# A change to a kernel

A Trainium2 kernel in raw Bass for eight cores. Each change is traced through the code before it is run; then its result is given, and at the end why.

## The inputs

From the reference program:

~~~python
kernel_name = 'mk_seq_postln_d1_jaxref_1024_ce3937'
def setup_inputs(seed: int = 0):
    np.random.seed(seed)
    _w = jnp.asarray
    def _L0_attn_setup():
        import jax, jax.numpy as jnp
        import numpy as np
        HEADS = 16
        NUM_CHUNKS = 8
        key = jax.random.key(seed)
        ks = jax.random.split(key, 6)
        B, T, C = (4, 4096, 1024)
        s = 1.0 / np.sqrt(C)
        x = jax.random.normal(ks[0], (B, T, C), jnp.float32)
        Wqkv = jax.random.normal(ks[1], (3 * C, C), jnp.float32) * s
        Wout = jax.random.normal(ks[2], (C, C), jnp.float32) * s
        bout = jnp.zeros((C,), jnp.float32)
        Wl1 = jax.random.normal(ks[3], (64, 1), jnp.float32)
        bl1 = jnp.zeros((64,), jnp.float32)
        Wl2 = jax.random.normal(ks[4], (HEADS, 64), jnp.float32) * 0.125
        bl2 = jnp.zeros((HEADS,), jnp.float32)
        return dict(x=x, Wqkv=Wqkv, Wout=Wout, bout=bout, Wl1=Wl1, bl1=bl1, Wl2=Wl2, bl2=bl2)
    _L0_attn_in = _L0_attn_setup()
    def _L0_ffn_setup():
        import jax, jax.numpy as jnp
        import numpy as np
        E = 8
        key = jax.random.key(seed)
        k0, k1, k2, k3 = jax.random.split(key, 4)
        B, S, H, F = (4, 4096, 1024, 4096)
        x = jax.random.normal(k0, (B, S, H), jnp.float32)
        Wr = jax.random.normal(k1, (E, H), jnp.float32) * 0.02
        W1 = jax.random.normal(k2, (E, H, F), jnp.float32) * 0.02
        b1 = jnp.zeros((E, F), jnp.float32)
        W2 = jax.random.normal(k3, (E, F, H), jnp.float32) * 0.02
        b2 = jnp.zeros((E, H), jnp.float32)
        return {'x': x, 'Wr': Wr, 'W1': W1, 'b1': b1, 'W2': W2, 'b2': b2}
    _L0_ffn_in = _L0_ffn_setup()
    _d = {
        "L0_attn_x": _L0_attn_in["x"],
        "L0_attn_Wqkv": _L0_attn_in["Wqkv"],
        "L0_attn_Wout": _L0_attn_in["Wout"],
        "L0_attn_bout": _L0_attn_in["bout"],
        "L0_attn_Wl1": _L0_attn_in["Wl1"],
        "L0_attn_bl1": _L0_attn_in["bl1"],
        "L0_attn_Wl2": _L0_attn_in["Wl2"],
        "L0_attn_bl2": _L0_attn_in["bl2"],
        "L0_ffn_Wr": _L0_ffn_in["Wr"],
        "L0_ffn_W1": _L0_ffn_in["W1"],
        "L0_ffn_b1": _L0_ffn_in["b1"],
        "L0_ffn_W2": _L0_ffn_in["W2"],
        "L0_ffn_b2": _L0_ffn_in["b2"],
    }
    _x0 = _d["L0_attn_x"]
    _d["L0_attn_x"] = jax.random.normal(jax.random.fold_in(jax.random.key(seed), 1), (8, 2048, 1024), dtype=_x0.dtype)
    del _x0
    return _d
~~~

## The kernel

This version passes the check below.

~~~python
import numpy as np
import ml_dtypes
import concourse.bass as bass
import concourse.mybir as mybir
from concourse.bass_utils import run_bass_kernel_spmd
F32 = mybir.dt.float32
BF16 = mybir.dt.bfloat16
I32 = mybir.dt.int32
AF = mybir.ActivationFunctionType
ALU = mybir.AluOpType
AX = mybir.AxisListType
T = 2048
C = 1024
H = 16
FF = 4096
NE = 8
EPS = 1e-5
MAGIC = 0x5F1FFFF9
K1 = 0.703952253
K2 = 2.38924456
NP = 32
NU = 64
NT = 16
HS = 70
SEM_NAMES = (
    "cst", "lc", "c_id", "bout_in", "b2_in", "pos", "iota", "logpos", "h1", "small",
    "lam_mm", "lam", "lam0", "lsplit", "c_sel",
    "tr_mm", "tr_out", "b6_mm", "b6_out", "b7_mm", "b7_out", "sc_mm", "av_mm", "av_out",
    "mx", "ex", "rc", "psc", "xb", "bn", "mv", "lnv", "rs", "nw", "nrm", "nrmb",
    "h_mm", "gelu", "y_mm", "z2", "rt_mm", "rt_sb", "rtt_mm", "rsm", "rex", "p7", "nmr",
    "x1id", "xb2", "bn2", "mv2", "lnv2", "rs2", "nrm2",
) + tuple(f"wq{j}" for j in range(8)) + tuple(f"wk{j}" for j in range(8)) \
  + tuple(f"wv{n}" for n in range(4)) + tuple(f"wo{n}" for n in range(4)) \
  + tuple(f"xt{b}{n}" for b in range(2) for n in range(4)) \
  + tuple(f"lam_in{i}" for i in range(4)) \
  + tuple(f"xr_in{i}" for i in range(6)) + tuple(f"z_st{i}" for i in range(6)) \
  + tuple(f"w1img{i}" for i in range(4)) + tuple(f"w2img{i}" for i in range(8)) \
  + tuple(f"w1_in{i}" for i in range(4)) + tuple(f"w2_in{i}" for i in range(8)) \
  + tuple(f"x1_in{i}" for i in range(2)) + tuple(f"out{i}" for i in range(4))
WO_HS = [23 + 2 * w for w in range(16)] + [57, 59, 61, 63, 64, 65, 66, 67]
WO_BY_HS = {i: w for w, i in enumerate(WO_HS)}
LN1_HS = [WO_HS[2 * t + 1] + 1 for t in range(12)]
LN1_BY_HS = {i: t for t, i in enumerate(LN1_HS)}
Z1_STEP = {(i + 1) // 2: t for t, i in enumerate(LN1_HS[:11])}
X1_BY_HS = {i + 2: t for t, i in enumerate(LN1_HS[:11])}
SLOT = [(t + 2) % 6 for t in range(NT)]
TURN = [SLOT[:t].count(SLOT[t]) for t in range(NT)]
def x_chunk_at(i):
    s, r = divmod(i - 2, 16)
    return (s + 1, r // 2) if 1 <= s <= 2 and r in (0, 2, 4, 6) else None
TR_USERS = []
B6_USERS = []
B7_USERS = []
for i in range(HS):
    g, odd = divmod(i, 2)
    if i >= 6:
        TR_USERS.append(("t", i - 6))
    if not odd:
        if g < NP:
            B6_USERS.append(("q", g))
            B7_USERS += [("l", g), ("k", g)]
    else:
        if g == 0:
            B6_USERS.append(("v", 0))
        if g + 1 < NP:
            B6_USERS.append(("v", g + 1))
    if i in WO_BY_HS:
        B7_USERS.append(("wo", WO_BY_HS[i]))
    if i in X1_BY_HS:
        TR_USERS.append(("x1", X1_BY_HS[i]))
B7_USERS += [("wo", w) for w in range(24, 32)]
TR_USERS += [("x1", t) for t in range(11, 16)]
TR_AT = {b: n + 1 for n, b in enumerate(TR_USERS)}
B6_AT = {b: n + 1 for n, b in enumerate(B6_USERS)}
B7_AT = {b: n + 1 for n, b in enumerate(B7_USERS)}
def build_nc():
    nc = bass.Bass("TRN2", target_bir_lowering=False, dynamic_dma_scratch_size=16384)
    x_d = nc.dram_tensor("x", [T, C], F32, kind="ExternalInput")
    xt_d = nc.dram_tensor("xt", [4, 128, 4096], F32, kind="ExternalInput")
    wqk_d = nc.dram_tensor("wqk", [16, 128, 1024], F32, kind="ExternalInput")
    wv_d = nc.dram_tensor("wv", [4, 128, 2048], F32, kind="ExternalInput")
    wo_d = nc.dram_tensor("wo", [4, 128, 2048], F32, kind="ExternalInput")
    bout_d = nc.dram_tensor("bout", [C], F32, kind="ExternalInput")
    cst_d = nc.dram_tensor("cst", [128, 160], F32, kind="ExternalInput")
    lc_d = nc.dram_tensor("lc", [128, 88], F32, kind="ExternalInput")
    w1_d = nc.dram_tensor("w1", [C, FF], F32, kind="ExternalInput")
    w2_d = nc.dram_tensor("w2", [FF, C], F32, kind="ExternalInput")
    b2_d = nc.dram_tensor("b2", [C], F32, kind="ExternalInput")
    out_d = nc.dram_tensor("out", [T, C], F32, kind="ExternalOutput")
    w1img_d = nc.dram_tensor("w1img", [128, 32768], BF16, kind="Internal")
    w2img_d = nc.dram_tensor("w2img", [128, 32768], BF16, kind="Internal")
    z1_d = nc.dram_tensor("z1d", [T, C], F32, kind="Internal")
    sel_np = np.zeros((64, 8, 2, 64), dtype=ml_dtypes.bfloat16)
    for j in range(48):
        sel_np[j, (j % 16) // 2, j % 2, :] = 1.0
    sel_d = nc.inline_tensor(sel_np.reshape(64, 1024), name="csel")
    ident_bf_d = nc.inline_tensor(np.eye(128, dtype=ml_dtypes.bfloat16), name="cidbf")
    A = nc.alloc_sbuf_tensor
    at = nc.alloc_sbuf_tensor_at
    identbf = A("identbf", [128, 128], BF16)
    cst = A("cst_sb", [128, 160], F32)
    wrT = A("wrT", [128, 64], BF16)
    mv = A("mv", [128, 32], F32)
    rstd = A("rstd", [128, 16], F32)
    nmr = A("nmr", [128, 16], F32)
    p7 = A("p7", [128, 16], F32)
    bns = A("bns", [128, 24], F32)
    mv2 = A("mv2", [128, 4], F32)
    rs2 = A("rs2", [128, 2], F32)
    lnt = A("lnt", [128, 4], F32)
    posb = A("posb", [128, 8], F32)
    nm = A("nm", [128, 8], F32)
    sm = A("sm", [128, 8], F32)
    rr = A("rr", [128, 8], F32)
    rst = A("rst", [128, 48], F32)
    lsc = A("lsc", [128, 512], F32)
    x1T = A("x1T", [128, 16384], BF16)
    w1f = A("w1f", [128, 8192], BF16)
    wqkvT = A("wqkvT", [128, 24576], BF16)
    hT = A("hT", [128, 16384], BF16)
    w2sb = A("w2sb", [128, 32768], BF16)
    bbc = A("bbc", [128, 1024], F32)
    xres = A("xres", [128, 2048], F32)
    a_x1T = nc.lookup_mloc(x1T).addr
    a_w1f = nc.lookup_mloc(w1f).addr
    a_wq = nc.lookup_mloc(wqkvT).addr
    a_h = nc.lookup_mloc(hT).addr
    a_w2 = nc.lookup_mloc(w2sb).addr
    w1r = at("w1r", [128, 24576], BF16, offset=a_wq)
    xT = at("xT", [128, 8192], BF16, offset=a_h)
    qT = at("qT", [128, 2048], BF16, offset=a_h + 16384)
    kT = at("kT", [128, 2048], BF16, offset=a_h + 20480)
    vtok = at("vtok", [128, 4096], BF16, offset=a_h + 24576)
    pex = at("pex", [128, 4096], BF16, offset=a_w2)
    pts = at("pts", [128, 2048], BF16, offset=a_w2 + 8192)
    lams = at("lams", [128, 1024], F32, offset=a_w2 + 12288)
    lamq = at("lamq", [64, 2048], BF16, offset=a_w2 + 20480)
    sel = at("sel", [64, 1024], BF16, offset=a_w2 + 24576)
    x1bf = at("x1bf", [128, 2048], BF16, offset=a_w2 + 28672)
    woT = at("woT", [128, 8192], BF16, offset=a_w2 + 32768)
    aoT = at("aoT", [128, 8192], BF16, offset=a_w2 + 49152)
    xring = at("xring", [128, 4096], F32, offset=a_w1f)
    h1 = at("h1", [64, 2048], F32, offset=a_x1T)
    lamrow = at("lamrow", [16, 2048], F32, offset=a_x1T + 8192)
    iota = at("iota_sb", [64, 512], F32, offset=a_x1T + 16384)
    lc = at("lc_sb", [128, 88], F32, offset=a_x1T + 18432)
    lhi = at("lhi", [16, 2048], BF16, offset=a_x1T + 20480)
    lmid = at("lmid", [16, 2048], BF16, offset=a_x1T + 24576)
    llo = at("llo", [16, 2048], BF16, offset=a_x1T + 28672)
    wl1col, bl1col, bl2col = lc[0:64, 16:17], lc[0:64, 17:18], lc[0:16, 18:19]
    identf = cst[:, 32:160]
    sc_ps = nc.alloc_psum_tensor("sc_ps", [128, 2048], F32)
    tr_ps = nc.alloc_psum_tensor("tr_ps", [128, 1024], BF16)
    av_ps = nc.alloc_psum_tensor("av_ps", [128, 512], F32)
    b6_ps = nc.alloc_psum_tensor("b6_ps", [128, 512], F32)
    b7_ps = nc.alloc_psum_tensor("b7_ps", [128, 512], F32)
    y_ps = (tr_ps[:, :].bitcast(F32), av_ps[:, :], b6_ps[:, :], b7_ps[:, :])
    sem = {s: nc.alloc_semaphore(name=s) for s in SEM_NAMES}
    def ap(t, row, np_, p0, c0, *dims):
        return bass.AP(t, p0 * row + c0, [[row, np_], *[list(d) for d in dims]])
    def xa(t, jh=None):
        buf, o = (xring, SLOT[t] * 1024) if SLOT[t] < 4 else (xres, (SLOT[t] - 4) * 1024)
        if jh is None:
            return buf[:, o:o + 1024]
        return buf[:, o + jh * 512:o + jh * 512 + 512]
    def xf(t, jh=None):
        o = (t % 2) * 1024
        if jh is None:
            return xres[:, o:o + 1024]
        return xres[:, o + jh * 512:o + jh * 512 + 512]
    def rows(d, t):
        return bass.AP(d, t * 128 * 1024, [[1024, 128], [1, 1024]])
    def w1_at(f, cc):
        fb, f8 = divmod(f, 8)
        if fb == 3:
            return w1f[:, cc * 1024 + f8 * 128:cc * 1024 + f8 * 128 + 128]
        o = fb * 8192 + cc * 1024 + f8 * 128
        return w1r[:, o:o + 128]
    W2_PLACE = (0, 1, 2, 4, 5, 6, 7, 3)
    def w2_at(f, jh):
        o = W2_PLACE[f // 4] * 4096 + (f % 4) * 1024 + jh * 512
        return w2sb[:, o:o + 512]
    def sync_program(e):
        e.dma_start(cst[:, :], cst_d.ap()).then_inc(sem["cst"], 16)
        e.dma_start(identbf[:, :], ident_bf_d.ap()).then_inc(sem["c_id"], 16)
        e.dma_start(sel[:, :], sel_d.ap()).then_inc(sem["c_sel"], 16)
        e.wait_ge(sem["lam0"], 1)
        for s in range(4):
            e.wait_ge(sem["lsplit"], 4 * s + 4)
            for n, part in enumerate((lhi, lmid, llo)):
                e.dma_start(ap(lamq, 2048, 16, 16 * n, s * 512, (1, 512)),
                            ap(part, 2048, 16, 0, s * 512, (1, 512))).then_inc(sem[f"lam_in{s}"], 16)
        e.dma_start(bbc[:, :], bass.AP(bout_d, 0, [[0, 128], [1, 1024]])).then_inc(sem["bout_in"], 16)
        for step in range(36):
            if 5 <= step < 11:
                e.wait_ge(sem["b7_out"], B7_AT[("k", step)])
                xa_load(e, step - 5)
            if step in Z1_STEP:
                z1_store(e, Z1_STEP[step])
            if step - 3 in Z1_STEP and Z1_STEP[step - 3] + 6 < NT:
                xa_load(e, Z1_STEP[step - 3] + 6)
            if step == 31:
                e.wait_ge(sem["b6_mm"], B6_AT[("v", 31)])
                e.wait_ge(sem["b7_mm"], B7_AT[("k", 31)])
                for fb in range(3):
                    e.wait_ge(sem[f"w1img{fb}"], 128)
                    e.dma_start(w1r[:, fb * 8192:fb * 8192 + 8192],
                                bass.AP(w1img_d, fb * 8192, [[32768, 128], [1, 8192]])).then_inc(sem[f"w1_in{fb}"], 16)
        for t in range(11, 14):
            z1_store(e, t)
        e.wait_ge(sem["nrmb"], 2)
        for t in range(10, 14):
            e.wait_ge(sem[f"z_st{SLOT[t]}"], 16 * (TURN[t] + 1))
        e.wait_ge(sem["w1img3"], 128)
        e.dma_start(w1f[:, :], bass.AP(w1img_d, 3 * 8192, [[32768, 128], [1, 8192]])).then_inc(sem["w1_in3"], 16)
        z1_store(e, 14)
        e.wait_ge(sem["b7_mm"], B7_AT[("wo", 31)])
        for n in range(3, 7):
            w2_load(e, n)
        z1_store(e, 15)
        e.wait_ge(sem["xb"], 16)
        e.dma_start(bbc[:, :], bass.AP(b2_d, 0, [[0, 128], [1, 1024]])).then_inc(sem["b2_in"], 16)
        e.wait_ge(sem["tr_mm"], TR_AT[("x1", 15)])
        w2_load(e, 7)
        for t in range(2):
            e.wait_ge(sem["nrmb"], 3 + t)
            e.wait_ge(sem[f"z_st{SLOT[14 + t]}"], 16 * (TURN[14 + t] + 1))
            e.dma_start(xf(t), rows(z1_d, t)).then_inc(sem[f"x1_in{t}"], 16)
        for t in range(NT):
            for jh in range(2):
                e.wait_ge(sem["nrm2"], 2 * t + jh + 1)
                e.dma_start(bass.AP(out_d, t * 128 * 1024 + jh * 512, [[1024, 128], [1, 512]]),
                            xf(t, jh)).then_inc(sem[f"out{2 * (t % 2) + jh}"], 16)
            if t + 2 < NT:
                e.wait_ge(sem[f"out{2 * (t % 2)}"], 16 * (t // 2 + 1))
                e.wait_ge(sem[f"out{2 * (t % 2) + 1}"], 16 * (t // 2 + 1))
                e.dma_start(xf(t), rows(z1_d, t + 2)).then_inc(sem[f"x1_in{t % 2}"], 16)
        for n in range(4):
            e.wait_ge(sem[f"out{n}"], 128)
        e.nop()
    def z1_store(e, t):
        e.wait_ge(sem["b7_out"], B7_AT[("wo", 2 * t + 1)])
        e.dma_start(rows(z1_d, t), xa(t)).then_inc(sem[f"z_st{SLOT[t]}"], 16)
    def xa_load(e, t):
        if t >= 6:
            e.wait_ge(sem["nrm"], t - 5)
            e.wait_ge(sem[f"z_st{SLOT[t]}"], 16 * TURN[t])
        e.dma_start(xa(t), rows(x_d, t)).then_inc(sem[f"xr_in{SLOT[t]}"], 16)
    def w2_load(e, n):
        e.wait_ge(sem[f"w2img{n}"], 64)
        e.dma_start(w2sb[:, W2_PLACE[n] * 4096:W2_PLACE[n] * 4096 + 4096],
                    bass.AP(w2img_d, n * 4096, [[32768, 128], [1, 4096]])).then_inc(sem[f"w2_in{n}"], 16)
    def xt_load(e, s, n):
        o = (s % 2) * 4096 + n * 1024
        e.dma_start(xT[:, o:o + 1024], bass.AP(xt_d, s * 128 * 4096 + n * 1024, [[4096, 128], [1, 1024]])).then_inc(
            sem[f"xt{s % 2}{n}"], 16)
    def wq_load(e, j):
        e.dma_start(wqkvT[:, j * 1024:j * 1024 + 1024], bass.AP(wqk_d, j * 128 * 1024, [[1024, 128], [1, 1024]])).then_inc(
            sem[f"wq{j}"], 16)
    def wk_load(e, j):
        e.dma_start(wqkvT[:, (8 + j) * 1024:(8 + j) * 1024 + 1024],
                    bass.AP(wqk_d, (8 + j) * 128 * 1024, [[1024, 128], [1, 1024]])).then_inc(sem[f"wk{j}"], 16)
    def wv_load(e, n):
        e.dma_start(wqkvT[:, 16384 + n * 2048:16384 + n * 2048 + 2048],
                    bass.AP(wv_d, n * 128 * 2048, [[2048, 128], [1, 2048]])).then_inc(sem[f"wv{n}"], 16)
    def wo_load(e, n):
        e.dma_start(woT[:, n * 2048:n * 2048 + 2048],
                    bass.AP(wo_d, n * 128 * 2048, [[2048, 128], [1, 2048]])).then_inc(sem[f"wo{n}"], 16)
    def gpsimd_program(e):
        wq_load(e, 0)
        e.iota(iota[:, :], [[1, 512]], base=0, channel_multiplier=0,
               allow_small_or_imprecise_dtypes=True).then_inc(sem["iota"], 1)
        for n in range(4):
            xt_load(e, 0, n)
        wk_load(e, 0)
        wv_load(e, 0)
        wq_load(e, 1)
        wk_load(e, 1)
        wv_load(e, 1)
        for j in range(2, 4):
            wq_load(e, j)
            wk_load(e, j)
        wv_load(e, 2)
        wv_load(e, 3)
        for j in range(4, 8):
            wq_load(e, j)
            wk_load(e, j)
        for n in range(4):
            xt_load(e, 1, n)
        for n in range(4):
            wo_load(e, n)
        for i in range(HS):
            g, odd = divmod(i, 2)
            u = i - 4
            if x_chunk_at(i) is not None:
                s, n = x_chunk_at(i)
                if n == 0:
                    e.wait_ge(sem["b6_mm"], B6_AT[("q", 8 * (s - 2) + 7)])
                    e.wait_ge(sem["b7_mm"], B7_AT[("k", 8 * (s - 2) + 7)])
                xt_load(e, s, n)
            if i in LN1_BY_HS:
                nmr_1(e, LN1_BY_HS[i])
            if 14 <= i < 66:
                image_dma(e, i - 14)
            if 0 <= u < NU:
                e.wait_ge(sem["rc"], u + 1)
                for j in range(4):
                    q = pex[:, (u % 4) * 1024 + j * 256:(u % 4) * 1024 + j * 256 + 256]
                    k = e.tensor_scalar(q, q, rr[:, (u % 2) * 4 + j:(u % 2) * 4 + j + 1], 1.0, ALU.mult, ALU.mult)
                k.then_inc(sem["psc"], 1)
            if i >= 17 and i % 4 == 1:
                add_bout(e, (i - 17) // 4)
        for t in range(14, 16):
            add_bout(e, t)
        e.wait_ge(sem["b7_out"], B7_AT[("k", 31)])
        e.wait_ge(sem["tr_mm"], TR_AT[("t", 63)])
        e.wait_ge(sem["av_mm"], 32)
        for f in range(12):
            e.dma_start(w2sb[:, f * 1024:f * 1024 + 1024],
                        bass.AP(w2_d, f * 128 * C, [[C, 128], [1, 1024]])).then_inc(sem[f"w2_in{f // 4}"], 16)
        for t in range(12, 16):
            nmr_1(e, t)
    def nmr_1(e, t):
        if t < 12:
            e.wait_ge(sem["rs"], t + 1)
        else:
            e.wait_ge(sem["nw"], 9 * (t - 11))
        e.tensor_scalar(nmr[:, t:t + 1], mv[:, 2 * t:2 * t + 1], rstd[:, t:t + 1], -1.0, ALU.mult, ALU.mult).then_inc(sem["nmr"], 1)
    def image_dma(e, n):
        if n < 32:
            fb, cc = divmod(n, 8)
            e.dma_start(bass.AP(w1img_d, fb * 8192 + cc * 1024, [[32768, 128], [1, 1024]]),
                        bass.AP(w1_d, cc * 128 * FF + fb * 1024, [[FF, 128], [1, 1024]])).then_inc(sem[f"w1img{fb}"], 16)
        else:
            f = n - 20
            e.dma_start(bass.AP(w2img_d, f * 1024, [[32768, 128], [1, 1024]]),
                        bass.AP(w2_d, f * 128 * C, [[C, 128], [1, 1024]])).then_inc(sem[f"w2img{f // 4}"], 16)
    def add_bout(e, t):
        if t == 0:
            e.wait_ge(sem["bout_in"], 16)
        e.wait_ge(sem[f"xr_in{SLOT[t]}"], 16 * (TURN[t] + 1))
        e.tensor_tensor(xa(t), xa(t), bbc[:, :], ALU.add).then_inc(sem["xb"], 1)
    def tensor_program(e):
        def mm(out, lhsT, rhs, start, stop):
            return e.matmul(out, lhsT, rhs, start=start, stop=stop, skip_group_check=True)
        def tr_bank(unit):
            if TR_AT[unit] > 1:
                e.wait_ge(sem["tr_out"], TR_AT[unit] - 1)
        def b6_bank(unit):
            if B6_AT[unit] > 1:
                e.wait_ge(sem["b6_out"], B6_AT[unit] - 1)
        def b7_bank(unit):
            if B7_AT[unit] > 1:
                e.wait_ge(sem["b7_out"], B7_AT[unit] - 1)
        def eight(dst, src):
            for cc in range(8):
                i = e.transpose(dst[:, cc * 128:cc * 128 + 128], src(cc), identbf[:, :])
            return i
        def x1_transpose(t):
            tr_bank(("x1", t))
            if t < 12:
                e.wait_ge(sem["nrm"], t + 1)
            else:
                e.wait_ge(sem["nrmb"], t - 11)
            o = (t % 2) * 1024
            eight(tr_ps, lambda cc: x1bf[:, o + cc * 128:o + cc * 128 + 128]).then_inc(sem["tr_mm"], 1)
        def xt_ready(s, n):
            e.wait_ge(sem[f"xt{s % 2}{n}"], 16 * (s // 2 + 1))
        def xT_at(s, cc, c0, n):
            o = (s % 2) * 4096 + cc * 512 + c0
            return xT[:, o:o + n]
        def q_unit(g):
            s, p = divmod(g, 8)
            b6_bank(("q", g))
            if s == 0:
                e.wait_ge(sem[f"wq{p}"], 16)
            for cc in range(8):
                if p == 0 and cc % 2 == 0:
                    xt_ready(s, cc // 2)
                i = mm(b6_ps[:, :], wqkvT[:, p * 1024 + cc * 128:p * 1024 + cc * 128 + 128], xT_at(s, cc, 0, 512), cc == 0, cc == 7)
            i.then_inc(sem["b6_mm"], 1)
        def k_unit(g):
            s, p = divmod(g, 8)
            b7_bank(("k", g))
            if s == 0:
                e.wait_ge(sem[f"wk{p}"], 16)
            for cc in range(8):
                o = (8 + p) * 1024 + cc * 128
                i = mm(b7_ps[:, :], wqkvT[:, o:o + 128], xT_at(s, cc, 0, 512), cc == 0, cc == 7)
            i.then_inc(sem["b7_mm"], 1)
        def v_unit(m):
            s, r = divmod(m, 8)
            hv, tt = divmod(r, 4)
            b6_bank(("v", m))
            if m < 4:
                a, half = divmod(m, 2)
                e.wait_ge(sem[f"wv{a}"], 16)
                for t2 in range(2):
                    for cc in range(8):
                        o = 16384 + a * 2048 + cc * 256
                        i = mm(b6_ps[:, t2 * 256:t2 * 256 + 256], xT_at(0, cc, (2 * half + t2) * 128, 128),
                               wqkvT[:, o:o + 256], cc == 0, cc == 7)
            else:
                for cc in range(8):
                    if s and r == 0 and cc % 2 == 0:
                        xt_ready(s, cc // 2)
                    if m == 4 and cc % 4 == 0:
                        e.wait_ge(sem[f"wv{2 + cc // 4}"], 16)
                    wv = ap(wqkvT, 24576, 128, 0, 16384 + cc * 256, (2048, 2), (1, 256)) if hv == 0 else \
                        wqkvT[:, 20480 + cc * 512:20480 + cc * 512 + 512]
                    i = mm(b6_ps[:, :], xT_at(s, cc, tt * 128, 128), wv, cc == 0, cc == 7)
            i.then_inc(sem["b6_mm"], 1)
        def wo_unit(w):
            s, r = divmod(w, 8)
            tt, jh = divmod(r, 2)
            b7_bank(("wo", w))
            if r == 0:
                e.wait_ge(sem["av_out"], 8 * s + 8)
            for cc in range(8):
                if w < 2 and cc % 4 == 0:
                    e.wait_ge(sem[f"wo{2 * jh + cc // 4}"], 16)
                o = (s % 2) * 4096 + cc * 512 + tt * 128
                i = mm(b7_ps[:, :], aoT[:, o:o + 128], woT[:, jh * 4096 + cc * 512:jh * 4096 + cc * 512 + 512], cc == 0, cc == 7)
            i.then_inc(sem["b7_mm"], 1)
        def score_pair(g):
            e.wait_ge(sem["b6_out"], B6_AT[("q", g)])
            e.wait_ge(sem["b7_out"], B7_AT[("k", g)])
            if g:
                e.wait_ge(sem["ex"], 2 * g)
            else:
                e.wait_ge(sem["lam"], 4)
            for c in range(2):
                o = (g % 4) * 512 + c * 256
                for qb in range(2):
                    for hh in range(2):
                        i = mm(sc_ps[:, c * 1024 + hh * 512 + qb * 256:c * 1024 + hh * 512 + qb * 256 + 256],
                               ap(qT, 2048, 64, 64 * hh, o + qb * 128, (1, 128)),
                               ap(kT, 2048, 64, 64 * hh, o, (1, 256)), True, True)
                i.then_inc(sem["sc_mm"], 1)
        def p_transpose(u):
            tr_bank(("t", u))
            e.wait_ge(sem["psc"], u + 1)
            if u == 0:
                e.wait_ge(sem["c_id"], 16)
            for hh in range(2):
                for kb in range(2):
                    for qb in range(2):
                        o = (u % 4) * 1024 + (hh * 2 + qb) * 256 + kb * 128
                        d = (hh * 2 + kb) * 256 + qb * 128
                        i = e.transpose(tr_ps[:, d:d + 128], pex[:, o:o + 128], identbf[:, :])
            i.then_inc(sem["tr_mm"], 1)
        def av_pair(g):
            n = g // 4
            e.wait_ge(sem["tr_out"], TR_AT[("t", 2 * g + 1)])
            if g:
                e.wait_ge(sem["av_out"], g)
            e.wait_ge(sem["b6_out"], B6_AT[("v", 4 * n + 3 if n else 2 * (g // 2) + 1)])
            for c in range(2):
                for kb in range(2):
                    for hh in range(2):
                        o = (n % 2) * 2048 + (2 * c + kb) * 512 + (g % 4) * 128 + hh * 64
                        i = mm(ap(av_ps, 512, 64, 64 * hh, c * 256, (1, 256)), vtok[:, o:o + 64],
                               pts[:, c * 1024 + (hh * 2 + kb) * 256:c * 1024 + (hh * 2 + kb) * 256 + 256],
                               kb == 0, kb == 1)
            i.then_inc(sem["av_mm"], 1)
        def h_unit(gi, f):
            n = 32 * gi + f
            if n < 4:
                e.wait_ge(sem["ex"], 63 + n // 2)
            else:
                e.wait_ge(sem["gelu"], n - 3)
            if gi == 0 and f % 8 == 0:
                e.wait_ge(sem[f"w1_in{f // 8}"], 16)
            if f == 0:
                e.wait_ge(sem["tr_out"], TR_AT[("x1", 4 * gi + 3)])
            for cc in range(8):
                o = gi * 4096 + cc * 512
                i = mm(sc_ps[:, (n % 4) * 512:(n % 4) * 512 + 512], w1_at(f, cc), x1T[:, o:o + 512], cc == 0, cc == 7)
            i.then_inc(sem["h_mm"], 1)
        def y_unit(gi, tt, jh):
            n = 8 * gi + 2 * tt + jh
            if n >= 4:
                e.wait_ge(sem["z2"], n - 3)
            elif n == 2:
                e.wait_ge(sem["rsm"], 2)
            for f in range(32):
                if n < 2 and f % 4 == 0:
                    e.wait_ge(sem[f"w2_in{f // 4}"], 64 if f < 12 else 16)
                if tt == 0 and jh == 0:
                    e.wait_ge(sem["gelu"], 32 * gi + f + 1)
                i = mm(y_ps[n % 4], hT[:, f * 512 + tt * 128:f * 512 + tt * 128 + 128], w2_at(f, jh), f == 0, f == 31)
                if n == 0 and f == 15:
                    router_back()
            i.then_inc(sem["y_mm"], 1)
        def router_scores():
            e.wait_ge(sem["tr_out"], TR_AT[("x1", 15)])
            e.wait_ge(sem["b7_out"], B7_AT[("wo", 31)])
            e.wait_ge(sem["small"], 1)
            for cc in range(8):
                for s in range(4):
                    i = mm(ap(b7_ps, 512, 8, 32 * s, 0, (1, 512)), wrT[:, cc * 8:cc * 8 + 8],
                           x1T[:, s * 4096 + cc * 512:s * 4096 + cc * 512 + 512], cc == 0, cc == 7)
            i.then_inc(sem["rt_mm"], 1)
        def router_back():
            e.wait_ge(sem["rt_sb"], 1)
            e.wait_ge(sem["cst"], 16)
            for tt in range(4):
                i = e.transpose(b6_ps[:, tt * 128:tt * 128 + 128], lsc[:, tt * 128:tt * 128 + 128], identf)
            i.then_inc(sem["rtt_mm"], 1)
        def lam_unit(s):
            e.wait_ge(sem["h1"], s + 1)
            i = mm(ap(sc_ps, 2048, 16, 0, s * 512, (1, 512)), lc[0:64, 0:16], h1[:, s * 512:s * 512 + 512], True, True)
            i.then_inc(sem["lam_mm"], 1)
        def lam_rows(g):
            s, p = divmod(g, 8)
            b7_bank(("l", g))
            if g == 0:
                e.wait_ge(sem["c_sel"], 16)
            if p == 0:
                e.wait_ge(sem[f"lam_in{s}"], 48)
            mm(b7_ps[:, :], sel[:, p * 128:p * 128 + 128], lamq[:, s * 512:s * 512 + 512], True, True).then_inc(sem["b7_mm"], 1)
        e.wait_ge(sem["lc"], 16)
        e.wait_ge(sem["h1"], 1)
        lam_unit(0)
        for i in range(HS):
            g, odd = divmod(i, 2)
            u = i - 4
            if 0 <= u < NU and not odd:
                score_pair(u // 2)
            if not odd and 0 < g < NP:
                lam_rows(g)
            if not odd and g < NP:
                q_unit(g)
            if odd:
                if g == 0:
                    v_unit(0)
                if g + 1 < NP:
                    v_unit(g + 1)
            if 0 <= u - 2 < NU:
                p_transpose(u - 2)
            if not odd:
                if g == 0:
                    lam_unit(1)
                    lam_unit(2)
                    lam_unit(3)
                    lam_rows(0)
                if g < NP:
                    k_unit(g)
            if i in WO_BY_HS:
                wo_unit(WO_BY_HS[i])
            if 0 <= u - 2 < NU and (u - 2) % 2:
                av_pair((u - 2) // 2)
            if i in X1_BY_HS:
                x1_transpose(X1_BY_HS[i])
            if i == 67:
                h_unit(0, 0)
            if i == 68:
                h_unit(0, 1)
                h_unit(0, 2)
            if i == 69:
                h_unit(0, 3)
        for f in range(4, 32):
            h_unit(0, f)
            if f < 20 and f % 2:
                wo_unit(24 + (f - 4) // 2)
            if f in (6, 12, 16, 20, 23):
                x1_transpose({6: 11, 12: 12, 16: 13, 20: 14, 23: 15}[f])
            if f == 29:
                router_scores()
        for gi in range(4):
            if gi:
                for f in range(32):
                    h_unit(gi, f)
            for tt in range(4):
                for jh in range(2):
                    y_unit(gi, tt, jh)
    def scalar_program(e):
        e.dma_start(lc[:, :], lc_d.ap()).then_inc(sem["lc"], 16)
        e.wait_ge(sem["pos"], 2)
        e.wait_ge(sem["iota"], 1)
        e.activation(h1[:, 0:512], iota[:, :], AF.Ln, bias=posb[0:64, 0:1], scale=1.0).then_inc(sem["logpos"], 1)
        e.wait_ge(sem["lc"], 16)
        e.wait_ge(sem["logpos"], 1)
        e.activation(h1[:, 0:512], h1[:, 0:512], AF.Relu, bias=bl1col, scale=wl1col).then_inc(sem["h1"], 1)
        for s in range(1, 4):
            e.activation(h1[:, s * 512:s * 512 + 512], iota[:, :], AF.Ln, bias=posb[0:64, s:s + 1], scale=1.0).then_inc(sem["logpos"], 1)
        e.wait_ge(sem["logpos"], 4)
        for s in range(1, 4):
            e.activation(h1[:, s * 512:s * 512 + 512], h1[:, s * 512:s * 512 + 512], AF.Relu,
                         bias=bl1col, scale=wl1col).then_inc(sem["h1"], 1)
        for s in range(4):
            e.wait_ge(sem["lam_mm"], s + 1)
            e.activation(lamrow[:, s * 512:s * 512 + 512], ap(sc_ps, 2048, 16, 0, s * 512, (1, 512)), AF.Sigmoid,
                         bias=bl2col, scale=1.0).then_inc(sem["lam"], 1)
            if s == 0:
                q_out(e, 0)
        lam_out(e, 0)
        for i in range(HS):
            g, odd = divmod(i, 2)
            u = i - 4
            if i in LN1_BY_HS:
                rstd_rows(e, LN1_BY_HS[i])
            if not odd and 0 < g < NP:
                lam_out(e, g)
            if 0 <= u < NU:
                e.wait_ge(sem["mx"], u + 1)
                if u >= 4:
                    e.wait_ge(sem["tr_mm"], TR_AT[("t", u - 4)])
                if u >= 2:
                    e.wait_ge(sem["rc"], u - 1)
                exp_part(e, u, 0)
                exp_part(e, u, 1)
            if odd and 0 <= u < NU:
                exp_part(e, u, 2)
                exp_part(e, u, 3).then_inc(sem["ex"], 1)
            if not odd and 0 < g < NP:
                q_out(e, g)
            if odd:
                if g == 0:
                    v_out(e, 0)
                if g + 1 < NP:
                    v_out(e, g + 1)
            if not odd and 0 <= u < NU:
                exp_part(e, u, 2)
                exp_part(e, u, 3).then_inc(sem["ex"], 1)
            if 0 <= u - 2 < NU and (u - 2) % 2:
                av_out(e, (u - 2) // 2)
            if i in LN1_BY_HS:
                ln1_act(e, LN1_BY_HS[i])
            if i == 68:
                gelu(e, 0)
                gelu(e, 1)
            if i == 69:
                gelu(e, 2)
                gelu(e, 3)
        for gi in range(4):
            for f in range(4 if gi == 0 else 0, 32):
                gelu(e, 32 * gi + f)
            if gi == 0:
                e.wait_ge(sem["rsm"], 2)
                e.activation(lsc[:, 0:128], lsc[:, 0:128], AF.Exp).then_inc(sem["rex"], 1)
                e.wait_ge(sem["nmr"], 16)
            x1_rows(e, 4 * gi)
            x1_rows(e, 4 * gi + 1)
            for tt in range(4):
                if gi == 3:
                    rstd_out(e, 12 + tt)
                if tt < 2:
                    x1_rows(e, 4 * gi + tt + 2)
    def rstd_rows(e, t):
        e.wait_ge(sem["mv"], t + 1)
        e.activation(lnt[:, 2:3], mv[:, 2 * t + 1:2 * t + 2], AF.Ln, bias=posb[:, 4:5], scale=1.0).then_inc(sem["lnv"], 1)
        e.wait_ge(sem["lnv"], t + 1)
        e.activation(rstd[:, t:t + 1], lnt[:, 2:3], AF.Exp, scale=-0.5).then_inc(sem["rs"], 1)
    def ln1_act(e, t):
        e.wait_ge(sem["nmr"], t + 1)
        if t >= 2:
            e.wait_ge(sem["tr_mm"], TR_AT[("x1", t - 2)])
        e.activation(x1bf[:, (t % 2) * 1024:(t % 2) * 1024 + 1024], xa(t), AF.Identity, bias=nmr[:, t:t + 1],
                     scale=rstd[:, t:t + 1]).then_inc(sem["nrm"], 1)
    def rstd_out(e, t):
        e.wait_ge(sem["mv2"], t + 1)
        e.activation(lnt[:, 2:3], mv2[:, (t % 2) * 2 + 1:(t % 2) * 2 + 2], AF.Ln, bias=posb[:, 4:5], scale=1.0).then_inc(sem["lnv2"], 1)
        e.wait_ge(sem["lnv2"], t - 11)
        e.activation(rs2[:, t % 2:t % 2 + 1], lnt[:, 2:3], AF.Exp, scale=-0.5).then_inc(sem["rs2"], 1)
    def gelu(e, n):
        gi, f = divmod(n, 32)
        e.wait_ge(sem["h_mm"], n + 1)
        if gi and f == 0:
            e.wait_ge(sem["y_mm"], 8 * gi)
        if n == 0:
            e.wait_ge(sem["sc_mm"], 64)
            e.wait_ge(sem["cst"], 16)
        if n == 24:
            e.wait_ge(sem["av_mm"], 32)
        e.activation(hT[:, f * 512:f * 512 + 512], sc_ps[:, (n % 4) * 512:(n % 4) * 512 + 512], AF.Gelu,
                     bias=cst[:, f:f + 1], scale=1.0).then_inc(sem["gelu"], 1)
    def exp_part(e, u, j):
        b = (u % 2) * 4 + j
        return e.activation(pex[:, (u % 4) * 1024 + j * 256:(u % 4) * 1024 + j * 256 + 256],
                            sc_ps[:, (u % 2) * 1024 + j * 256:(u % 2) * 1024 + j * 256 + 256], AF.Exp,
                            bias=nm[:, b:b + 1], scale=1.0, accum_out=sm[:, b:b + 1])
    def lam_out(e, g):
        e.wait_ge(sem["b7_mm"], B7_AT[("l", g)])
        if g >= 2:
            e.wait_ge(sem["b7_out"], B7_AT[("k", g - 2)])
        e.copy(lams[:, (g % 2) * 512:(g % 2) * 512 + 512], b7_ps[:, :]).then_inc(sem["b7_out"], 1)
    def q_out(e, g):
        e.wait_ge(sem["b6_mm"], B6_AT[("q", g)])
        if g >= 4:
            e.wait_ge(sem["sc_mm"], 2 * (g - 4) + 2)
        e.mul(qT[:, (g % 4) * 512:(g % 4) * 512 + 512], b6_ps[:, :], 0.125).then_inc(sem["b6_out"], 1)
    def v_out(e, m):
        n, tt = divmod(m, 4)
        e.wait_ge(sem["b6_mm"], B6_AT[("v", m)])
        if n >= 2 and tt == 0:
            e.wait_ge(sem["av_mm"], 4 * (n - 2) + 4)
        if m < 4:
            a, half = divmod(m, 2)
            e.copy(ap(vtok, 4096, 128, 0, half * 1024 + a * 256, (512, 2), (1, 256)),
                   ap(b6_ps, 512, 128, 0, 0, (256, 2), (1, 256))).then_inc(sem["b6_out"], 1)
        else:
            o = (n % 2) * 2048 + tt * 512
            e.copy(vtok[:, o:o + 512], b6_ps[:, :]).then_inc(sem["b6_out"], 1)
    def av_out(e, g):
        s, p = divmod(g, 8)
        e.wait_ge(sem["av_mm"], g + 1)
        if s >= 2 and p == 0:
            e.wait_ge(sem["b7_mm"], B7_AT[("wo", 8 * (s - 2) + 7)])
        o = (s % 2) * 4096 + p * 512
        e.copy(aoT[:, o:o + 512], av_ps[:, :]).then_inc(sem["av_out"], 1)
    def x1_rows(e, t):
        e.wait_ge(sem[f"x1_in{t % 2}"], 16 * (t // 2 + 1))
        e.activation(xf(t), xf(t), AF.Identity, bias=nmr[:, t:t + 1], scale=rstd[:, t:t + 1]).then_inc(sem["x1id"], 1)
    def vector_program(e):
        for s in range(4):
            k = e.memset(posb[:, s:s + 1], 512.0 * s + 1.0)
        k.then_inc(sem["pos"], 1)
        e.memset(posb[:, 4:5], EPS)
        e.memset(lsc[:, :], 0.0).then_inc(sem["pos"], 1)
        e.memset(lamq[:, :], 0.0).then_inc(sem["lam0"], 1)
        e.wait_ge(sem["lc"], 16)
        e.tensor_copy(wrT[:, :], lc[:, 24:88]).then_inc(sem["small"], 1)
        lam_split(e, 0)
        for i in range(HS):
            g, odd = divmod(i, 2)
            u = i - 4
            if 0 <= u < NU and not odd:
                row_max(e, u)
                row_max(e, u + 1)
            if 0 <= u - 2 < NU:
                v = u - 2
                e.wait_ge(sem["tr_mm"], TR_AT[("t", v)])
                if v >= 2:
                    e.wait_ge(sem["av_mm"], v // 2)
                e.tensor_copy(pts[:, (v % 2) * 1024:(v % 2) * 1024 + 1024], tr_ps[:, :]).then_inc(sem["tr_out"], 1)
            if not odd:
                if g < NP:
                    k_out(e, g)
                if g == 0:
                    for s in range(1, 4):
                        lam_split(e, s)
            if i in WO_BY_HS:
                z1_half(e, WO_BY_HS[i])
            if 0 <= u < NU:
                e.wait_ge(sem["ex"], u + 1)
                if u >= 2:
                    e.wait_ge(sem["psc"], u - 1)
                e.reciprocal(rr[:, (u % 2) * 4:(u % 2) * 4 + 4], sm[:, (u % 2) * 4:(u % 2) * 4 + 4]).then_inc(sem["rc"], 1)
            if i in WO_BY_HS:
                z1_stats(e, WO_BY_HS[i])
            if i in X1_BY_HS:
                x1_out(e, X1_BY_HS[i])
        for w in range(24, 32):
            z1_half(e, w)
            z1_stats(e, w)
            if w == 24:
                x1_out(e, 11)
            if w % 2:
                ln1_rows(e, w // 2)
            if w % 2 and w > 25:
                x1_out(e, w // 2 - 1)
        x1_out(e, 15)
        router_out(e)
        for t in range(NT):
            ln2_tile(e, t)
    def row_max(e, u):
        e.wait_ge(sem["sc_mm"], u + 1)
        e.tensor_reduce(nm[:, (u % 2) * 4:(u % 2) * 4 + 4],
                        ap(sc_ps, 2048, 128, 0, (u % 2) * 1024, (256, 4), (1, 256)),
                        AX.X, ALU.max, negate=True).then_inc(sem["mx"], 1)
    def eight_of(t):
        return t[:, :].rearrange("p (a b) -> p a b", a=8)
    def lam_split(e, s):
        o = s * 512
        row, hi, mid, lo = (t[:, o:o + 512] for t in (lamrow, lhi, lmid, llo))
        e.wait_ge(sem["lam"], s + 1)
        e.tensor_copy(hi, row).then_inc(sem["lsplit"], 1)
        e.wait_ge(sem["lsplit"], 4 * s + 1)
        e.tensor_tensor(row, row, hi, ALU.subtract).then_inc(sem["lsplit"], 1)
        e.wait_ge(sem["lsplit"], 4 * s + 2)
        e.tensor_copy(mid, row).then_inc(sem["lsplit"], 1)
        e.wait_ge(sem["lsplit"], 4 * s + 3)
        e.tensor_tensor(lo, row, mid, ALU.subtract).then_inc(sem["lsplit"], 1)
    def k_out(e, g):
        e.wait_ge(sem["b7_mm"], B7_AT[("k", g)])
        e.wait_ge(sem["b7_out"], B7_AT[("l", g)])
        if g >= 4:
            e.wait_ge(sem["sc_mm"], 2 * (g - 4) + 2)
        e.tensor_tensor(kT[:, (g % 4) * 512:(g % 4) * 512 + 512], b7_ps[:, :], lams[:, (g % 2) * 512:(g % 2) * 512 + 512],
                        ALU.mult).then_inc(sem["b7_out"], 1)
    def z1_half(e, w):
        t, jh = divmod(w, 2)
        e.wait_ge(sem["b7_mm"], B7_AT[("wo", w)])
        e.wait_ge(sem["xb"], t + 1)
        e.tensor_tensor(xa(t, jh), b7_ps[:, :], xa(t, jh), ALU.add).then_inc(sem["b7_out"], 1)
    def z1_stats(e, w):
        t, jh = divmod(w, 2)
        e.wait_ge(sem["b7_out"], B7_AT[("wo", w)])
        if t:
            e.wait_ge(sem["mv"], t)
        e.bn_stats(bns[:, jh * 6:jh * 6 + 6], xa(t, jh)).then_inc(sem["bn"], 1)
        if jh:
            e.wait_ge(sem["bn"], w + 1)
            e.bn_aggr(mv[:, 2 * t:2 * t + 2], bns[:, 0:12]).then_inc(sem["mv"], 1)
    def rsqrt(e, n0, var, y):
        v, t = lnt[:, 0:1], lnt[:, 1:2]
        e.tensor_scalar(v, var, EPS, None, ALU.add).then_inc(sem["nw"], 1)
        e.wait_ge(sem["nw"], n0 + 1)
        e.tensor_scalar(t.bitcast(I32), v.bitcast(I32), 1, None, ALU.logical_shift_right).then_inc(sem["nw"], 1)
        e.wait_ge(sem["nw"], n0 + 2)
        e.tensor_scalar(y.bitcast(I32), t.bitcast(I32), -1.0, float(MAGIC), ALU.mult, ALU.add).then_inc(sem["nw"], 1)
        for r, (a, b) in enumerate(((-K1, K1 * K2), (-0.5, 1.5))):
            e.wait_ge(sem["nw"], n0 + 3 * r + 3)
            e.scalar_tensor_tensor(t, v, y, y, ALU.mult, ALU.mult).then_inc(sem["nw"], 1)
            e.wait_ge(sem["nw"], n0 + 3 * r + 4)
            e.tensor_scalar(t, t, a, b, ALU.mult, ALU.add).then_inc(sem["nw"], 1)
            e.wait_ge(sem["nw"], n0 + 3 * r + 5)
            e.tensor_tensor(y, y, t, ALU.mult).then_inc(sem["nw"], 1)
    def ln1_rows(e, t):
        e.wait_ge(sem["mv"], t + 1)
        rsqrt(e, 9 * (t - 12), mv[:, 2 * t + 1:2 * t + 2], rstd[:, t:t + 1])
        e.wait_ge(sem["nw"], 9 * (t - 12) + 9)
        e.wait_ge(sem["tr_mm"], TR_AT[("x1", t - 2)])
        e.tensor_scalar(x1bf[:, (t % 2) * 1024:(t % 2) * 1024 + 1024], xa(t), mv[:, 2 * t:2 * t + 1], rstd[:, t:t + 1],
                        ALU.subtract, ALU.mult).then_inc(sem["nrmb"], 1)
    def x1_out(e, t):
        s, tt = divmod(t, 4)
        e.wait_ge(sem["tr_mm"], TR_AT[("x1", t)])
        e.tensor_copy(ap(x1T, 16384, 128, 0, s * 4096 + tt * 128, (512, 8), (1, 128)), eight_of(tr_ps)).then_inc(sem["tr_out"], 1)
    def router_out(e):
        e.wait_ge(sem["rt_mm"], 1)
        e.tensor_copy(lsc[:, :], b7_ps[:, :]).then_inc(sem["rt_sb"], 1)
        e.wait_ge(sem["rtt_mm"], 1)
        logits = ap(b6_ps, 512, 128, 0, 0, (128, 4), (32, 4), (1, 8))
        m, s, r = rst[:, 0:16], rst[:, 16:32], rst[:, 32:48]
        ex = lsc[:, 0:128].rearrange("p (a b c) -> p a b c", a=4, b=4)
        e.tensor_reduce(m, logits, AX.X, ALU.max).then_inc(sem["rsm"], 1)
        e.wait_ge(sem["rsm"], 1)
        e.tensor_tensor(ex, logits, ap(rst, 48, 128, 0, 0, (4, 4), (1, 4), (0, 8)), ALU.subtract).then_inc(sem["rsm"], 1)
        e.wait_ge(sem["rex"], 1)
        e.tensor_reduce(s, ex, AX.X, ALU.add).then_inc(sem["rsm"], 1)
        e.wait_ge(sem["rsm"], 3)
        e.reciprocal(r, s).then_inc(sem["rsm"], 1)
        e.wait_ge(sem["rsm"], 4)
        e.tensor_tensor(p7[:, :], r, ap(lsc, 512, 128, 0, 7, (8, 16)), ALU.mult).then_inc(sem["p7"], 1)
    def ln2_tile(e, t):
        gi, tt = divmod(t, 4)
        p = p7[:, tt * 4 + gi:tt * 4 + gi + 1]
        if t == 0:
            e.wait_ge(sem["b2_in"], 16)
            e.wait_ge(sem["p7"], 1)
        e.wait_ge(sem["x1id"], t + 1)
        e.scalar_tensor_tensor(xf(t), bbc[:, :], p, xf(t), ALU.mult, ALU.add).then_inc(sem["xb2"], 1)
        e.wait_ge(sem["xb2"], t + 1)
        for jh in range(2):
            e.wait_ge(sem["y_mm"], 2 * t + jh + 1)
            e.scalar_tensor_tensor(xf(t, jh), y_ps[(2 * t + jh) % 4], p, xf(t, jh), ALU.mult, ALU.add).then_inc(sem["z2"], 1)
            e.wait_ge(sem["z2"], 2 * t + jh + 1)
            if t:
                e.wait_ge(sem["mv2"], t)
            e.bn_stats(bns[:, 12 + jh * 6:18 + jh * 6], xf(t, jh)).then_inc(sem["bn2"], 1)
        m = mv2[:, (t % 2) * 2:(t % 2) * 2 + 2]
        r = rs2[:, t % 2:t % 2 + 1]
        e.wait_ge(sem["bn2"], 2 * t + 2)
        e.bn_aggr(m, bns[:, 12:24]).then_inc(sem["mv2"], 1)
        e.wait_ge(sem["mv2"], t + 1)
        if t < 12:
            rsqrt(e, 36 + 9 * t, m[:, 1:2], r)
            e.wait_ge(sem["nw"], 36 + 9 * t + 9)
        else:
            e.wait_ge(sem["rs2"], t - 11)
        for jh in range(2):
            e.tensor_scalar(xf(t, jh), xf(t, jh), m[:, 0:1], r, ALU.subtract, ALU.mult).then_inc(sem["nrm2"], 1)
    with nc.Block() as block, nc.allow_low_precision(
            reason="bf16 matmul operands by design; fp32 accumulation stays in PSUM"):
        @block.tensor
        def _(eng):
            tensor_program(eng)
        @block.vector
        def _(eng):
            vector_program(eng)
        @block.scalar
        def _(eng):
            scalar_program(eng)
        @block.gpsimd
        def _(eng):
            gpsimd_program(eng)
        @block.sync
        def _(eng):
            sync_program(eng)
    return nc
_NC_CACHE = None
def kernel(L0_attn_x, L0_attn_Wqkv, L0_attn_Wout, L0_attn_bout, L0_attn_Wl1,
           L0_attn_bl1, L0_attn_Wl2, L0_attn_bl2, L0_ffn_Wr, L0_ffn_W1, L0_ffn_b1,
           L0_ffn_W2, L0_ffn_b2):
    nc = build_nc()
    x = np.ascontiguousarray(np.asarray(L0_attn_x, dtype=np.float32))
    wqkv = np.asarray(L0_attn_Wqkv, np.float32)
    wout = np.asarray(L0_attn_Wout, np.float32)
    wr = np.asarray(L0_ffn_Wr, np.float32)
    bl2 = np.asarray(L0_attn_bl2, np.float32)
    wl2 = np.asarray(L0_attn_Wl2, np.float32)
    cst = np.concatenate([np.asarray(L0_ffn_b1, np.float32)[NE - 1].reshape(32, 128).T,
                          np.eye(128, dtype=np.float32)], axis=1)
    lc = np.zeros((128, 88), np.float32)
    lc[0:64, 0:16] = wl2.T
    lc[0:64, 16] = np.asarray(L0_attn_Wl1, np.float32)[:, 0]
    lc[0:64, 17] = np.asarray(L0_attn_bl1, np.float32)
    lc[0:16, 18] = bl2
    lc[:, 24:88] = wr.reshape(NE, 8, 128).transpose(2, 1, 0).reshape(128, 64)
    common = {
        "wqk": np.ascontiguousarray(wqkv[:2 * C].reshape(16, 128, 8, 128).transpose(0, 3, 2, 1).reshape(16, 128, 1024)),
        "wv": np.ascontiguousarray(np.concatenate([
            wqkv[2 * C:2 * C + 512].reshape(2, 256, 8, 128).transpose(0, 3, 2, 1).reshape(2, 128, 2048),
            wqkv[2 * C + 512:].reshape(512, 2, 4, 128).transpose(1, 3, 2, 0).reshape(2, 128, 2048)], axis=0)),
        "wo": np.ascontiguousarray(wout.reshape(2, 512, 2, 4, 128).transpose(0, 2, 4, 3, 1).reshape(4, 128, 2048)),
        "bout": np.ascontiguousarray(np.asarray(L0_attn_bout, np.float32)),
        "cst": np.ascontiguousarray(cst),
        "lc": lc,
        "w1": np.ascontiguousarray(np.asarray(L0_ffn_W1, np.float32)[NE - 1]),
        "w2": np.ascontiguousarray(np.asarray(L0_ffn_W2, np.float32)[NE - 1]),
        "b2": np.ascontiguousarray(np.asarray(L0_ffn_b2, np.float32)[NE - 1]),
    }
    in_maps = [dict(common, x=np.ascontiguousarray(x[b]),
                    xt=np.ascontiguousarray(x[b].reshape(4, 512, 8, 128).transpose(0, 3, 2, 1).reshape(4, 128, 4096)))
               for b in range(8)]
    res = run_bass_kernel_spmd(nc, in_maps, core_ids=list(range(8)))
    out = np.stack([np.asarray(res.results[b]["out"], dtype=np.float32)
                    for b in range(8)], axis=0)
    return out
~~~

## The check

Each version is built for the chip and then run in the instruction-level simulator with its race detector on. The run must end, and the outputs must be finite and agree with the reference within bounds. A version can fail by a data race, a semaphore race, a deadlock, NaN or inf, wrong values, a read of memory that it has not written, or a refusal by the build. The simulator fills memory that was never written with NaN and refuses most reads of bytes that still belong to an earlier tile. The race detector takes semaphore waits and drains, with what follows from them, as order. Queue order serves between TensorE's matmuls and transposes, except in the row-tile case below; on another engine it does not order a compute instruction's write after an earlier compute instruction's read, whatever the distance. It also counts as data races, when nothing orders them, two engines on one PSUM bank and 32-partition quadrant, reads included; two matmuls from different row tiles of one tiling mode into one bank and quadrant; and two Pool instructions in which different Q7 cores both read or both write the same 16 partitions, the cores being counted from each operand's start partition. A wait on an engine's compute instruction covers its earlier compute instructions. Most reads of SBUF or PSUM bytes last written under another tensor's name are refused, padding included.

## Change 1, to the kernel above

~~~diff
--- before.py
+++ after.py
@@ -28,7 +28,7 @@
     "tr_mm", "tr_out", "b6_mm", "b6_out", "b7_mm", "b7_out", "sc_mm", "av_mm", "av_out",
     "mx", "ex", "rc", "psc", "xb", "bn", "mv", "lnv", "rs", "nw", "nrm", "nrmb",
     "h_mm", "gelu", "y_mm", "z2", "rt_mm", "rt_sb", "rtt_mm", "rsm", "rex", "p7", "nmr",
-    "x1id", "xb2", "bn2", "mv2", "lnv2", "rs2", "nrm2",
+    "x1t", "x1id", "xb2", "bn2", "mv2", "lnv2", "rs2", "nrm2",
 ) + tuple(f"wq{j}" for j in range(8)) + tuple(f"wk{j}" for j in range(8)) \
   + tuple(f"wv{n}" for n in range(4)) + tuple(f"wo{n}" for n in range(4)) \
   + tuple(f"xt{b}{n}" for b in range(2) for n in range(4)) \
@@ -42,7 +42,9 @@
 LN1_HS = [WO_HS[2 * t + 1] + 1 for t in range(12)]
 LN1_BY_HS = {i: t for t, i in enumerate(LN1_HS)}
 Z1_STEP = {(i + 1) // 2: t for t, i in enumerate(LN1_HS[:11])}
-X1_BY_HS = {i + 2: t for t, i in enumerate(LN1_HS[:11])}
+X1_DMA = 9
+X1_STEP = {(i + 1) // 2 + 1: t for t, i in enumerate(LN1_HS[:X1_DMA])}
+X1_BY_HS = {LN1_HS[t] + 2: t for t in range(X1_DMA, 11)}
 SLOT = [(t + 2) % 6 for t in range(NT)]
 TURN = [SLOT[:t].count(SLOT[t]) for t in range(NT)]
 def x_chunk_at(i):
@@ -197,6 +199,8 @@
                 xa_load(e, step - 5)
             if step in Z1_STEP:
                 z1_store(e, Z1_STEP[step])
+            if step in X1_STEP:
+                x1_dma(e, X1_STEP[step])
             if step - 3 in Z1_STEP and Z1_STEP[step - 3] + 6 < NT:
                 xa_load(e, Z1_STEP[step - 3] + 6)
             if step == 31:
@@ -238,6 +242,11 @@
         for n in range(4):
             e.wait_ge(sem[f"out{n}"], 128)
         e.nop()
+    def x1_dma(e, t):
+        s, tt = divmod(t, 4)
+        e.wait_ge(sem["nrm"], t + 1)
+        e.dma_start_transpose(ap(x1T, 16384, 128, 0, s * 4096 + tt * 128, (512, 8), (1, 128)),
+                              x1bf[:, (t % 2) * 1024:(t % 2) * 1024 + 1024]).then_inc(sem["x1t"], 16)
     def z1_store(e, t):
         e.wait_ge(sem["b7_out"], B7_AT[("wo", 2 * t + 1)])
         e.dma_start(rows(z1_d, t), xa(t)).then_inc(sem[f"z_st{SLOT[t]}"], 16)
@@ -472,7 +481,10 @@
             if gi == 0 and f % 8 == 0:
                 e.wait_ge(sem[f"w1_in{f // 8}"], 16)
             if f == 0:
-                e.wait_ge(sem["tr_out"], TR_AT[("x1", 4 * gi + 3)])
+                if gi == 0:
+                    e.wait_ge(sem["x1t"], 16 * X1_DMA)
+                if gi >= 2:
+                    e.wait_ge(sem["tr_out"], TR_AT[("x1", 4 * gi + 3)])
             for cc in range(8):
                 o = gi * 4096 + cc * 512
                 i = mm(sc_ps[:, (n % 4) * 512:(n % 4) * 512 + 512], w1_at(f, cc), x1T[:, o:o + 512], cc == 0, cc == 7)
@@ -654,7 +666,9 @@
         e.activation(rstd[:, t:t + 1], lnt[:, 2:3], AF.Exp, scale=-0.5).then_inc(sem["rs"], 1)
     def ln1_act(e, t):
         e.wait_ge(sem["nmr"], t + 1)
-        if t >= 2:
+        if 2 <= t < X1_DMA + 2:
+            e.wait_ge(sem["x1t"], 16 * (t - 1))
+        elif t >= 2:
             e.wait_ge(sem["tr_mm"], TR_AT[("x1", t - 2)])
         e.activation(x1bf[:, (t % 2) * 1024:(t % 2) * 1024 + 1024], xa(t), AF.Identity, bias=nmr[:, t:t + 1],
                      scale=rstd[:, t:t + 1]).then_inc(sem["nrm"], 1)
~~~

### Trace

1. The diff, hunk by hunk.
 - `SEM_NAMES` gains `x1t`.
 - `X1_DMA = 9`; `X1_STEP` is new, and `X1_BY_HS` shrinks to t = 9, 10. This alters `TR_USERS` and `TR_AT`.
 - The sync step loop calls `x1_dma` between `z1_store` and `xa_load`.
 - `x1_dma` transposes an `x1bf` half into `x1T` by DMA and adds 16 to `x1t`.
 - `h_unit` at f == 0 waits on `x1t` (144) for gi 0, nothing for gi 1, and `tr_out` for gi 2 and 3.
 - `ln1_act` for 2 <= t < 11 waits on `x1t` at 16*(t-1); t = 11 keeps `tr_mm`.

2. Tables. `LN1_HS` = 26, 30, 34, 38, 42, 46, 50, 54, 60, 64, 66, 68. `Z1_STEP` keys are 13, 15, 17, 19, 21, 23, 25, 27, 30, 32, 33. `X1_STEP` keys are 14, 16, 18, 20, 22, 24, 26, 28, 31 for t = 0..8. `X1_BY_HS` = {66: 9, 68: 10}. Does any remaining lookup name a removed key ("x1", 0..8)? `h_unit` uses x1 11 and x1 15. `ln1_act(11)` uses x1 9. `ln1_rows` 12..15 uses x1 10..13. The tail and `router_scores` use 15. No missing key.

3. Do the counts on `tr_mm`/`tr_out` still match the program order? At i = 66 the PE does `p_transpose(60)`, then `x1_transpose(9)`; at 68 it does 62, then x1 10. The `TR_USERS` loop appends "t" before "x1" at each i. VectorE copies `pts` for v = i-6, then runs `x1_out` from the same table. The counts agree, and x1 11..15 follow in the tail on both sides.

4. Does the sync queue deadlock? `x1_dma(0)` at step 14 waits `nrm` >= 1, which comes from `ln1_act(0)` in half-step 26. That needs tile 0, loaded at step 5, and no later sync instruction. For t = 3 (step 20), tile 3 was loaded by step 8. For t = 8 (step 31), tile 8 was loaded at step 20 through `Z1_STEP[2] + 3`. The w1r loads at step 31 come after `x1_dma(8)` and are first needed by the `h_unit` calls. On the other side, `ln1_act(2)` at half-step 34 waits for DMA 0, which needs only `nrm` 1. `ln1_act(10)` waits 144, DMA 8, which needs `nrm` 9. No cycle.

5. The operand. Source: `x1bf` half, 128 partitions by 1024 bf16, in SBUF. Destination: 128 partitions, 8 blocks at step 512, runs of 128, so element (p, cc, tok) should take in[tok, cc*128+p], the layout `x1_out` produced. The Trainium skill's DMA page asks for an HWDGE engine, an SBUF destination, a 2-byte dtype, partitions in multiples of 16 and 32-byte alignment. The queue is SP; the bytes start at multiples of 256 inside tensors at aligned offsets. The only transposing stream is SP's, so the two-stream corruption does not arise, and there are no remote writes. Whether the builder takes the three-dimensional output is not shown by a printed line.

6. Bytes under `x1T`. `h1`, `lamrow`, `iota`, `lc` and `lhi`/`lmid`/`llo` share them. DMA 0 (s = 0) overwrites `h1` at 0..8191, last read by `lam_unit(3)`, which ScalarE awaits through `lam_mm` 4 before it reaches `ln1_act(0)`. DMA 8 (s = 2) covers parts of `iota`, `lc` and `lhi`. The `lhi` copies ended before `lam_rows(24)` passed `lam_in3` at 48, and that precedes `nrm` 9 through later waits of ScalarE on PE. These close.

7. `h_unit`. Before gi 0, wait 144 equals nine DMAs times 16, the whole total, so tiles 0..8 have landed whichever order they finished in. gi 1 reads tiles 4..7, covered by the same earlier PE wait. gi 2 reads 8..11: 8 by `x1t`, 9..11 by `tr_out` of x1 11. Closed. The later `w2_load(7)` over `x1bf` waits for `tr_mm` of x1 15, which is after that PE wait, so the DMA reads of `x1bf` are over.

8. `ln1_act`, the reuse of the halves:
 `e.wait_ge(sem["x1t"], 16 * (t - 1))`.
 For t = 2 the value is 16 and must mean that DMA 0 has finished reading half 0. Can other increments meet it? DMA 1 also adds to `x1t`. It is issued at step 16 after `e.wait_ge(sem["nrm"], t + 1)`, that is `nrm` >= 2, from `ln1_act(1)`. `ln1_act(1)` has t < 2 and takes neither branch, so it never waits on DMA 0. Between steps 14 and 16 sync does `z1_store(1)`, waiting `b7_out`, and no wait on `x1t`. So DMA 0 and DMA 1 can both be in flight while ScalarE stands at `x1t` >= 16.

9. Middle trip, t = 6: the wait is 80, meant for DMAs 0..4. DMA 5, issued at step 24, needs `nrm` 6, from `ln1_act(5)`, which waited 64, DMAs 0..3. DMA 4 need not be complete. Its increments and those of DMA 5 mix, so 80 can be reached with part of DMA 4 outstanding. Last trip, t = 10: the wait is 144, the total of nine DMAs, and is sound. The trip t = 9 waits 128 with DMA 8 possibly in flight: DMA 8 needs `nrm` 9, from `ln1_act(8)`, which waited only 112. So t = 2..9 are exposed.

10. Does queue order rescue it? Both DMAs are on SP. The Trainium skill's DMA page says that up to 16 engines finish independently, that completion is not FIFO per issuing engine, and that two in-flight DMAs sharing one semaphore can pass an intermediate wait early; its advice is one semaphore per in-flight slot. Is there another edge from DMA t-2's completion to DMA t-1's issue? The only waits on `x1t` are in `ln1_act` and in `h_unit(0, 0)` at half-step 67, and neither precedes the issue. Elsewhere intermediate waits use a semaphore per slot (`z_st`, `xr_in`, `x1_in`), while shared counts are awaited only at totals such as 128, 64 or 48. `x1t` breaks that pattern.

11. Weighing. The consequence would also be an overwrite of `x1bf` while DMA t-2 reads it, but that follows from the same ambiguous wait. The structure makes the ambiguity present on any schedule the ordering allows, first at `ln1_act(2)`. A refusal of the transpose operand by the builder is the remaining alternative, without a printed line to support it. The forecast is a semaphore race on `x1t`: the wait at 16 can be met by increments of DMA 0 and DMA 1 mixed.

Verdict before the run: it fails with a semaphore race (chance of passing: 10 in 100).

### Result

The version failed with a semaphore race.

~~~text
SemaphoreRace: Activation (I-7132) waits for semaphore $147 x1t >= 16, which can be met by SP (I-8431) (incremented it to 16) and also by SP (I-8435) (incremented it to 32): on hardware the wait may pass after either.
~~~

## Trying a fix

Steps 8 to 10 found it: Activation's wait at 16 is `ln1_act(2)`, SP (I-8431) is DMA 0 and SP (I-8435), reaching 32, is DMA 1. Each `x1bf` half needs its own semaphore, in `x1_dma`, `ln1_act` and `h_unit`.

~~~diff
--- before.py
+++ after.py
@@ -29,5 +29,5 @@
     "mx", "ex", "rc", "psc", "xb", "bn", "mv", "lnv", "rs", "nw", "nrm", "nrmb",
     "h_mm", "gelu", "y_mm", "z2", "rt_mm", "rt_sb", "rtt_mm", "rsm", "rex", "p7", "nmr",
-    "x1t", "x1id", "xb2", "bn2", "mv2", "lnv2", "rs2", "nrm2",
+    "x1t0", "x1t1", "x1id", "xb2", "bn2", "mv2", "lnv2", "rs2", "nrm2",
 ) + tuple(f"wq{j}" for j in range(8)) + tuple(f"wk{j}" for j in range(8)) \
   + tuple(f"wv{n}" for n in range(4)) + tuple(f"wo{n}" for n in range(4)) \
@@ -247,5 +247,5 @@
         e.wait_ge(sem["nrm"], t + 1)
         e.dma_start_transpose(ap(x1T, 16384, 128, 0, s * 4096 + tt * 128, (512, 8), (1, 128)),
-                              x1bf[:, (t % 2) * 1024:(t % 2) * 1024 + 1024]).then_inc(sem["x1t"], 16)
+                              x1bf[:, (t % 2) * 1024:(t % 2) * 1024 + 1024]).then_inc(sem[f"x1t{t % 2}"], 16)
     def z1_store(e, t):
         e.wait_ge(sem["b7_out"], B7_AT[("wo", 2 * t + 1)])
@@ -483,5 +483,6 @@
             if f == 0:
                 if gi == 0:
-                    e.wait_ge(sem["x1t"], 16 * X1_DMA)
+                    e.wait_ge(sem["x1t0"], 16 * ((X1_DMA + 1) // 2))
+                    e.wait_ge(sem["x1t1"], 16 * (X1_DMA // 2))
                 if gi >= 2:
                     e.wait_ge(sem["tr_out"], TR_AT[("x1", 4 * gi + 3)])
@@ -668,5 +669,5 @@
         e.wait_ge(sem["nmr"], t + 1)
         if 2 <= t < X1_DMA + 2:
-            e.wait_ge(sem["x1t"], 16 * (t - 1))
+            e.wait_ge(sem[f"x1t{t % 2}"], 16 * (t // 2))
         elif t >= 2:
             e.wait_ge(sem["tr_mm"], TR_AT[("x1", t - 2)])
~~~

`ln1_act(t)` waits for 16 * (t // 2), the total through DMA t-2 on its half. DMA t needs `nrm` t+1, which follows that wait, so no later increment can meet it. The totals before `h_unit(0, 0)` are 80 and 64 for five and four DMAs. No cycle is added. What remains is the transpose's three-dimensional destination, whose element order the first run did not confirm, or a data race hidden until now. Chance of passing: 85 in 100.

The patched version passed the check.

The run confirms the per-half counts, and its passing comparison with the reference settles the destination's element order; the patched version was not run on a chip. The patch cures the fault and keeps all nine DMA transposes and the overlap between the two halves, at the price of one more semaphore. The increment and both waits changed together, so no hunk is proven alone. Two semaphores are not the only possible cure: with the single `x1t`, a wait in `x1_dma` for `16 * t` before the issue of transpose t would also order the increments, but it would keep two transposes from being in flight together (not run).

## Why change 1 failed

The deciding rule is in the Trainium skill's DMA page: the engines of a DMA finish independently, issue order is not completion order, and an intermediate count on a semaphore that DMAs in flight share does not tell which of them has finished. Before the change, `ln1_act` waited on `tr_mm`, which TensorE raises by one at the end of each unit and in program order, so an intermediate count named one unit. By that page a chip could be harmed: mixed increments may reach the count early, and the activation would overwrite `x1bf` while the transpose still reads it (not run).

The trace in hindsight. The forecast was right, and by the true cause. Step 8 decided it, and step 9 extends it correctly to t = 2..9.

Step 10 is right that the other shared counts are awaited at totals: `w1img` (8 × 16), `w2img` and the first three `w2_in` (4 × 16) and `lam_in` (3 × 16). Its words "neither precedes the issue" hold for t = 2 only. From t = 3 on, `ln1_act(t-1)` waits on `x1t` before transpose t-1 is issued, through `nrm`, but only for the count of transposes 0 to t-3. That leaves transpose t-2 open, so the conclusion stands.

Step 5 left the builder's view of the transpose operand open; the patched version keeps that operand and passes, so the build accepts it.

To carry over. When several DMAs add to one semaphore and a wait uses an intermediate count, check that every DMA whose increments the wait does not count is ordered after that wait, or after the completion of the DMAs that it counts. If one is not, add that order, or give each buffer slot its own semaphore and make the same check there.
